# A change to a kernel

A Trainium2 kernel in raw Bass. Each change is traced through the code before it is run; then its result is given, and at the end why.

## The inputs

From the reference program:

~~~python
kernel_name = 'mk_conv_attn_hybrid_d2_conv_nhwc1024_r4_ac42e3'
~~~

The reference program's inputs, by name, type and shape:

~~~text
x: float32 [16, 16, 16, 256]
L0_conv_t: float32 [16]
L0_conv_weights1: float32 [16, 16, 16, 2]
L0_conv_ke_weights: float32 [4, 8, 32]
L0_conv_ke_bias: float32 [1, 1, 32]
L1_attn_W_q: float32 [256, 256]
L1_attn_W_k: float32 [256, 256]
L1_attn_W_v: float32 [256, 256]
L1_attn_W_o: float32 [256, 256]
L1_ffn_router_w: float32 [256, 8]
L1_ffn_w_fc: float32 [8, 256, 1024]
L1_ffn_w_proj: float32 [8, 1024, 256]
~~~

## The kernel

This version passes the check below. Parts that the changes do not touch are left out, as marked.

~~~python
from contextlib import ExitStack
import numpy as np
import concourse.bass as bass
from concourse import mybir
F32 = mybir.dt.float32
BF16 = mybir.dt.bfloat16
F32R = mybir.dt.float32r
I32 = mybir.dt.int32
ALU = mybir.AluOpType
ACT = mybir.ActivationFunctionType
AX_X = mybir.AxisListType.X
P = 128
B, HT, WI, D = 16, 16, 16, 256
TOK = B * HT * WI
SEQ = HT * WI
NT = TOK // P
DH = D // P
MODES = 16
MC = 2 * MODES
NG = WI * MC // P
HEADS, MIDCH = 4, 32
CHUNKS = 4
CB = B // CHUNKS
CT = CB * DH
GN_EPS, LN_EPS = 1e-5, 1e-5
E, DFF = 8, 1024
FC = DFF // P
PICKS = 2
PAIRS = B // 2
EARLY_PAIRS = PAIRS - 2
PT = NT // PAIRS
WHERE = 64
GS = 256
GROUPS = (TOK * PICKS - E) // GS + E
ROW_W, ROW_ID = D, D + E
ROW = D + E + 1
REGION = TOK + GS
LATE = 3
LATE_BEHIND = 3, 5, 7
assert LATE_BEHIND[-1] < TOK // GS
IDLE_ROW = E * REGION
MASKED = -2.0 ** 100
MAGIC = 1.5 * 2.0 ** 23
TWO_PI = 2.0 * np.pi
PI_LOW = 3.1415925
def two_pi_parts():
    parts, rest = [], TWO_PI
    for _ in range(3):
        step = 2.0 ** (np.floor(np.log2(rest)) - 8)
        parts.append(float(np.floor(rest / step) * step))
        rest -= parts[-1]
    return parts + [float(np.float32(rest))]
TIME_PARTS = (P, P, 3, HT)
CONV_PARTS = (NG * WI * 2, NG * WI * 2, 3 * MC, DH * MC, P, 2)
ATTN_PARTS = (P, P, 2 * P, 2 * PT * E, DH * E)
def split(a, parts):
    ends = np.cumsum(parts)
    return [a[:, int(end - n):int(end)] for end, n in zip(ends, parts)]
def constants():
# ... lines 60 to 64 left out
    idft = np.stack([np.cos(angle.T) * weight, -np.sin(angle.T) * weight], axis=1).reshape(MC, D)
# ... lines 66 to 70 left out
    masks = np.tile(masks, (4, 1, 1))
# ... lines 72 to 76 left out
    angles = np.stack([np.tile(freqs, 2), np.repeat([1.0, 0.0], half), np.repeat([0.0, 1.0], half)], axis=1)
# ... lines 78 to 81 left out
    experts = np.stack([np.tile(E - np.arange(E), (P, PT, 1)), np.tile(REGION * np.arange(E), (P, PT, 1))], axis=1)
# ... lines 83 to 89 left out
def hybrid_block(nc, x_tok_d, x_ch_d, time_in_d, conv_in_d, w_in_d, attn_in_d, w_ffn_d, c_ident_d, c_idft_d, c_fill_d,
                 c_ids_d, c_numbers_d, out_d, slots_d):
    with ExitStack() as ctx:
        start = -(-nc.sbuf_base // 32) * 32
        ctx.enter_context(nc.sbuf_tensor("arena", [P, nc.sbuf_usable_end - start - 64], mybir.dt.uint8))
        filled = {}
        def place(area, name, shape, dt=F32):
            at = filled.setdefault(area, AREAS[area][0])
            size = -(-int(np.prod(shape[1:])) * 4 // 32) * 32
            assert at + size <= AREAS[area][1], (area, name)
            filled[area] = at + size
            return nc.alloc_sbuf_tensor_at(name, shape, dt, offset=start + at)
        EXPERT = (DH * DFF + FC * D) * 4
        SENT_BYTES = 6912
        end = (nc.sbuf_usable_end - start - 64) // 32 * 32
        weights_at = end - E * EXPERT
        AREAS = {
# ... lines 107 to 113 left out
        def at(name, shape, dt=F32):
            return place("attention", name, shape, dt)
        def cv(name, shape, dt=F32):
            return place("conv", name, shape, dt)
        def ff(name, shape, dt=F32):
            return place("ffn", name, shape, dt)
        def ps(name):
            return ctx.enter_context(nc.psum_tensor(name, [P, 512], F32))
        def sem(name):
            return ctx.enter_context(nc.semaphore(name))
# ... lines 124 to 129 left out
        add_id = place("always", "add_id", [P, 2], I32)
        xc = cv("xc", [P, DH, TOK])
        time_in = cv("time_in", [MIDCH, sum(TIME_PARTS)])
        temb_rw, temb_iw, angles, t_row = split(time_in[:, :], TIME_PARTS)
        conv_in = cv("conv_in", [P, sum(CONV_PARTS)])
        mixr_w, mixi_w, masks, dft, group, bias = split(conv_in[:, :], CONV_PARTS)
        mixr_w, mixi_w = (a.rearrange("p (g o c) -> p g o c", g=NG, o=WI) for a in (mixr_w, mixi_w))
        masks = masks.rearrange("p (n m) -> p n m", n=3)
        dft = dft.rearrange("p (h m) -> p h m", h=DH)
        idft = cv("idft", [MC, D])
        w_in = cv("w_in", [P, 4, DH, D])
        wq, wk, wv, wo_t = (w_in[:, n] for n in range(4))
        mix_r = cv("mix_r", [P, NG, WI, MODES, 2])
        mix_i = cv("mix_i", [P, NG, WI, MODES, 2])
        mix_abs = cv("mix_abs", [P, WI, MODES, 2])
        sq = cv("sq", [P, NG * WI, 2])
        wsq = cv("wsq", [P, NG * WI])
        wabs = cv("wabs", [P, NG * WI])
        wabs_sum = cv("wabs_sum", [P, WI])
        ang = cv("ang", [MIDCH, 4, HT])
        emb = cv("emb", [MIDCH, HT])
        temb = cv("temb", [P, 2, HT])
        tsq = cv("tsq", [P, 2, HT])
        tpow = cv("tpow", [P, HT])
        tabs = cv("tabs", [P, HT])
        inv = cv("inv", [P, NG * HT])
        gst = cv("gst", [P, CHUNKS, CT, 6])
        gmv = cv("gmv", [P, CHUNKS, CT, 2])
        ggm = cv("ggm", [P, CHUNKS, CT, 2])
        gsq = cv("gsq", [P, CHUNKS, CT])
        gvar = cv("gvar", [P, CHUNKS, CT])
        gsd = cv("gsd", [P, CHUNKS, CT])
        grs = cv("grs", [P, CHUNKS, CT])
        gnb = cv("gnb", [P, CHUNKS, CT])
        zr = at("zr", [P, NG, B, HT])
        zi = at("zi", [P, NG, B, HT])
        x = at("x", [P, NT, D])
        power = at("power", [P, 4])
        attn_in = at("attn_in", [P, sum(ATTN_PARTS)])
        ident_in, causal, counting, experts, router = split(attn_in[:, :], ATTN_PARTS)
        counting = counting.rearrange("p (n q) -> p n q", n=2)
        experts = experts.rearrange("p (n t e) -> p n t e", n=2, t=PT)
        router = router.rearrange("p (h e) -> p h e", h=DH)
        causal_16 = at("causal_16", [P, P], BF16)
        ident_16 = at("ident_16", [P, P], BF16)
        spec_parts = at("spec_parts", [3 * MC, SEQ], F32R)
        idft_parts = at("idft_parts", [3 * MC, D], F32R)
        ids = place("sent", "ids", [P, NT], I32)
        fill = place("sent", "fill", [P, 2, ROW])
        spec = at("spec", [MC, TOK])
        qk_w = at("qk_w", [P, DH, D])
        vo_w = at("vo_w", [P, DH, D])
        st = at("st", [P, 4, 6])
        mv = at("mv", [P, 4, 2])
        rs = at("rs", [P, 4])
        xn = at("xn", [P, 2, D])
        xn2 = at("xn2", [P, 2, D])
        xn2_kept = at("xn2_kept", [P, NT, D])
        row = [place("sent", f"row{n}", [P, 2, ROW]) for n in range(2)]
        xn_t = at("xn_t", [P, DH, SEQ])
        xn2_t = at("xn2_t", [P, DH, SEQ])
        g_t = at("g_t", [P, DH, SEQ])
        v_b = at("v_b", [P, 2, D])
        p_b = at("p_b", [P, 3 * P])
# ... lines 194 to 209 left out
        before = at("before", [P, PT, E])
# ... lines 211 to 230 left out
        y = ff("y", [P, 2, D])
        psT1, psT2, psG, psV, psS, psP, psO, psI = banks = [ps(n) for n in (
            "psT1", "psT2", "psG", "psV", "psS", "psP", "psO", "psI")]
        ld_emb, ld_qkvo, ld_conv, ld_attn, ld_ident, ld_idft = (
            sem(n) for n in ("ld_emb", "ld_qkvo", "ld_conv", "ld_attn", "ld_ident", "ld_idft"))
        ld_x = [sem("ld_x_first"), sem("ld_x_rest")]
        ld_xc = [sem(f"ld_xc{c}") for c in range(CHUNKS)]
        emb_step, emb_ready, sin_ready, temb_mm, temb_step, temb_ready = (
            sem(n) for n in ("emb_step", "emb_ready", "sin_ready", "temb_mm", "temb_step", "temb_ready"))
        mix_built, wabs_step, wabs_ready, norm_mm, inv_step, inv_ready = (
            sem(n) for n in ("mix_built", "wabs_step", "wabs_ready", "norm_mm", "inv_step", "inv_ready"))
        qkvo_mm, qkvo_ready = sem("qkvo_mm"), sem("qkvo_ready")
        gn_step, gn_stats, gn_mm, gn_var, gn_sd, gn_rs, gn_done, gn_done_dve = (
            sem(n) for n in ("gn_step", "gn_stats", "gn_mm", "gn_var", "gn_sd", "gn_rs", "gn_done", "gn_done_dve"))
        dft_mm, z_ready, mix_mm, spec_ready = (sem(n) for n in ("dft_mm", "z_ready", "mix_mm", "spec_ready"))
        idft_step, idft_ready = sem("idft_step"), sem("idft_ready")
        spec_upper, spec_upper_act, idft_mm, x1_ready, xn_ready = (
            sem(n) for n in ("spec_upper", "spec_upper_act", "idft_mm", "x1_ready", "xn_ready"))
        stats_ready, mv_ready, var_ready, rs_ready = (
            [sem(f"{n}{norm}") for norm in (1, 2)] for n in ("stats_ready", "mv_ready", "var_ready", "rs_ready"))
        t1_mm, xnt_ready, g_mm, gt_ready, v_mm, v_ready, s_mm = (
            sem(n) for n in ("t1_mm", "xnt_ready", "g_mm", "gt_ready", "v_mm", "v_ready", "s_mm"))
        mask_ready, nmax_ready, probs_ready, pt_mm, pt_ready, pv_mm, rinv_ready = (
            sem(n) for n in ("mask_ready", "nmax_ready", "probs_ready", "pt_mm", "pt_ready", "pv_mm", "rinv_ready"))
        x2_ready, xn2_ready, t2_mm, xn2t_ready, r_mm, logits_ready = (
            sem(n) for n in ("x2_ready", "xn2_ready", "t2_mm", "xn2t_ready", "r_mm", "logits_ready"))
        power_ready = sem("power_ready")
        ld_route, ld_numbers, row_ready, pick_step, ones_ready = (
            sem(n) for n in ("ld_route", "ld_numbers", "row_ready", "pick_step", "ones_ready"))
        pool_passed, dve_passed, sp_passed, act_passed = (
            sem(n) for n in ("pool_passed", "dve_passed", "sp_passed", "act_passed"))
        kept, top_step, gap_ready, ratio_ready, weights_ready, picked_ready, before_ready = (
            sem(n) for n in ("kept", "top_step", "gap_ready", "ratio_ready", "weights_ready", "picked_ready", "before_ready"))
        where_mm, where_read, slot_step, slot_ready, row_filled, x2_stored = (
            sem(n) for n in ("where_mm", "where_read", "slot_step", "slot_ready", "row_filled", "x2_stored"))
        scattered = [sem("scattered_even"), sem("scattered_odd")]
        spec_lower = sem("spec_lower")
        wabs_summed, exp_loaded = sem("wabs_summed"), sem("exp_loaded")
        need_step, slots_complete, late_ready = sem("need_step"), sem("slots_complete"), sem("late_ready")
        rows_ready = sem("rows_ready")
        counts_mm, plan_step, plan_ready, filled_up, idle_stored = (
            sem(n) for n in ("counts_mm", "plan_step", "plan_ready", "filled_up", "idle_stored"))
        ld_w = sem("ld_w")
        xg_loaded, xg_t_mm, x_hi_ready, x_lo_ready, meta_read, up_mm, gelu_done, h_hi_ready, h_ready = (
            sem(n) for n in ("xg_loaded", "xg_t_mm", "x_hi_ready", "x_lo_ready", "meta_read", "up_mm", "gelu_done", "h_hi_ready", "h_ready"))
        fc_hi_ready, fc_lo_ready, pj_hi_ready, pj_lo_ready, down_mm, y_ready, id_ready, y_added = (
            sem(n) for n in ("fc_hi_ready", "fc_lo_ready", "pj_hi_ready", "pj_lo_ready", "down_mm", "y_ready", "id_ready", "y_added"))
        def gn_tile(c, n):
            at = (c * CB + n // DH) * SEQ
            return xc[:, n % DH, at:at + SEQ]
        def on(b):
            return not isinstance(b, int) or 0 <= b < B
        def later(b):
            return not isinstance(b, int) or b > 0
        def weights_in(eng, e):
            if e:
                eng.wait_ge(ld_w, 16 * e)
            eng.dma_start(w_ffn[:, (e + LATE) % E, :], w_ffn_d[e]).then_inc(ld_w, 16)
        def slots_there(eng):
            for half in range(2):
                eng.wait_ge(scattered[half], SENT * PAIRS)
            eng.wait_ge(filled_up, 16 * E)
        def load_group(eng, g):
            at_row = eng.value_load(table[0:1, 1, bass.ds(g, 1)], min_val=0, max_val=IDLE_ROW)
            eng.dma_start(xg[:, :, :], slots_d[bass.ds(at_row, GS)].rearrange("(s p) r -> p s r", p=P)).then_inc(xg_loaded, 16)
        def after_attention(eng):
            eng.wait_ge(x2_stored, 16 * (B + 1))
            eng.wait_ge(row_filled, B)
            eng.wait_ge(counts_mm, 1)
            eng.wait_ge(plan_ready, 2)
            eng.wait_ge(late_ready, 1)
        SENT = 16 * 2 * PICKS
        NORM_TILES = slice(0, 2), slice(2, 4)
        def slots_of(j):
            return slot_last if isinstance(j, int) and j == PAIRS - 1 else slot
        def g_on(g):
            return not isinstance(g, int) or 0 <= g < GROUPS
        def run_groups(eng, body):
            body(0, 0)
            pairs = (GROUPS - 2) // 2
            with eng.Fori(0, pairs) as i:
                body(i * 2 + 1, 1)
                body(i * 2 + 2, 0)
            for g in range(1 + 2 * pairs, GROUPS):
                body(g, g % 2)
        def on_pair(j):
            return not isinstance(j, int) or 0 <= j < PAIRS
        def run_attention(eng, body):
            for k in range(-1, 5):
                body(k, k % 2, (k - 4) // 2)
            with eng.Fori(0, (B - 8) // 2) as i:
                body(i * 2 + 5, 1, i)
                body(i * 2 + 6, 0, i + 1)
            for k in range(B - 3, B + 5):
                body(k, k % 2, (k - 4) // 2)
        block = ctx.enter_context(nc.Block())
        @block.sync
        def _(sp):
# ... lines 329 to 336 left out
            sp.dma_start(ident[:, :], c_ident_d).then_inc(ld_ident, 16)
            sp.dma_start(idft[:, :], c_idft_d).then_inc(ld_idft, 16)
            for n, at in enumerate((slice(0, NT // 4), slice(NT // 4, NT))):
                sp.dma_start(x[:, at, :], x_tok_d.rearrange("(n p) d -> p n d", p=P)[:, at, :]).then_inc(ld_x[n], 16)
# ... lines 341 to 352 left out
            with sp.Fori(0, B) as b:
                sp.wait_ge(x2_ready, b * 2 + 2)
                sp.dma_start(out_d[bass.ds(b * SEQ, SEQ)].rearrange("(s p) d -> p s d", p=P),
                             x[:, bass.ds(b * 2, 2), :]).then_inc(x2_stored, 16)
            sp.wait_ge(plan_ready, 2)
            for e in range(E):
# ... lines 359 to 378 left out
        def _(pool):
            nc.gpsimd.memset(power[:, :], -0.5).then_inc(power_ready, 1)
            pool.wait_ge(power_ready, 1)
            pool.sem_inc(slots_complete, 1)
            pool.wait_ge(ld_conv, 16)
            for src, dst, m in ((mixr_w, mix_r, 0), (mixi_w, mix_i, 1)):
                for g in range(NG):
                    nc.gpsimd.tensor_tensor(
                        dst[:, g], src[:, g].unsqueeze(2).broadcast_to([P, WI, MODES, 2]),
                        masks[:, m].rearrange("p (a x c) -> p a x c", a=1, c=2).broadcast_to([P, WI, MODES, 2]),
                        ALU.mult).then_inc(mix_built, 1)
            pool.wait_ge(wabs_summed, 1)
            nc.gpsimd.tensor_tensor(
                mix_abs[:, :], wabs_sum[:, :].rearrange("p (o x c) -> p o x c", x=1, c=1).broadcast_to([P, WI, MODES, 2]),
                masks[:, 2].rearrange("p (a x c) -> p a x c", a=1, c=2).broadcast_to([P, WI, MODES, 2]),
                ALU.mult).then_inc(mix_built, 1)
            def gate():
                pool.sem_inc(pool_passed, 1)
            def rsqrt(b, norm):
                t = NORM_TILES[norm]
                pool.wait_ge(var_ready[norm], b + 1)
                nc.gpsimd.tensor_tensor(rs[:, t], rs[:, t], power[:, t], ALU.pow).then_inc(rs_ready[norm], 1)
            def split_spec(b):
                this = spec[:, bass.ds(b * SEQ, SEQ)]
                pool.wait_ge(idft_mm, b)
                gate()
                nc.gpsimd.tensor_copy(spec_parts[0:MC, :], this).then_inc(spec_upper, 1)
                pool.wait_ge(spec_upper, b + 1)
                gate()
                nc.gpsimd.tensor_tensor(spec_parts[2 * MC:, :], this, spec_parts[0:MC, :].bitcast(F32),
                                        ALU.subtract).then_inc(spec_lower, 1)
                pool.wait_ge(spec_lower, b + 1)
                gate()
            def scatter(b, half, j):
                pool.wait_ge(row_filled, b + 1)
                pool.wait_ge(weights_ready, j + 1)
                gate()
                tiles = slice(2 * half, 2 * half + 2)
                to = slots_of(j)
                nc.gpsimd.tensor_copy(row[half][:, :, ROW_W:ROW_W + E], weights[:, tiles, :]).then_inc(row_ready, 1)
                nc.gpsimd.tensor_copy(row[half][:, :, ROW_ID].bitcast(I32), ids[:, bass.ds(b * 2, 2)]).then_inc(row_ready, 1)
                pool.wait_ge(row_ready, b * 2 + 2)
                pool.wait_ge(slot_ready, j + 1)
                gate()
                for s in range(2):
                    t = 2 * half + s
                    for n in range(PICKS):
                        nc.gpsimd.indirect_dma_start(
                            slots_d, bass.IndirectOffsetOnAxis(ap=to[:, n, t:t + 1], axis=0), row[half][:, s, :],
                            None).then_inc(scattered[half], 16)
            def pool_slot(k, odd, j):
                if on(k + 1):
                    rsqrt(k + 1, 0)
                if on(k + 2):
                    split_spec(k + 2)
                if on(k - 1):
                    rsqrt(k - 1, 1)
                if on(k - 5):
                    scatter(k - 5, 0 if odd else 1, j if odd else j - 1)
            pool.wait_ge(ld_route, 16 * 2)
            run_attention(pool, pool_slot)
            def add(g):
                if later(g):
                    pool.wait_ge(y_added, g * 32)
                pool.wait_ge(meta_read, g * 2 + 2)
                gate()
                nc.gpsimd.tensor_copy(add_id[:, :], slot_id[:, bass.ds(g, 1), :]).then_inc(id_ready, 1)
                pool.wait_ge(y_ready, g * 2 + 2)
                pool.wait_ge(id_ready, g + 1)
                gate()
                for s in range(2):
                    nc.gpsimd.indirect_dma_start(
                        out_d, bass.IndirectOffsetOnAxis(ap=add_id[:, s:s + 1], axis=0), y[:, s, :], None,
                        compute_op=ALU.add).then_inc(y_added, 16)
            def proj_lower(g):
                e = pool.value_load(table[0:1, 0, bass.ds(g, 1)], min_val=0, max_val=E - 1)
                for a in range(2):
                    pool.wait_ge(pj_hi_ready, g * 2 + a + 1)
                    nc.gpsimd.tensor_tensor(
                        pj_lo[:, 4 * a:4 * a + 4, :],
                        w_ffn[:, bass.ds(e, 1), (2 + a) * DFF:(3 + a) * DFF].rearrange("p a (c d) -> p (a c) d", d=D),
                        pj_hi[:, 4 * a:4 * a + 4, :].bitcast(F32), ALU.subtract).then_inc(pj_lo_ready, 1)
            after_attention(pool)
            slots_there(pool)
# ... lines 463 to 471 left out
        def _(act):
# ... lines 473 to 488 left out
            for n, (w, bank) in enumerate(((qk_w, psS), (vo_w, psP))):
                act.wait_ge(qkvo_mm, n + 1)
                nc.scalar.activation(w[:, :, :], bank[:, :], ACT.Copy).then_inc(qkvo_ready, 1)
            def copy(out, src, done, **kw):
                nc.scalar.activation(out, src, ACT.Copy, **kw).then_inc(done, 1)
            def normed_in(b):
                act.wait_ge(t1_mm, b + 1)
                if later(b):
                    act.wait_ge(s_mm, b)
                copy(xn_t[:, :, :], psT1[:, :], xnt_ready)
            def keys_in(b):
                act.wait_ge(g_mm, b + 1)
                copy(g_t[:, :, :], psG[:, :], gt_ready, scale=float(D) ** -0.5)
            def router_in(b):
                act.wait_ge(t2_mm, b + 1)
                if later(b):
                    act.wait_ge(r_mm, b)
                copy(xn2_t[:, :, :], psT2[:, :], xn2t_ready)
            def keep(b):
                act.wait_ge(xn2_ready, b * 2 + 2)
                copy(xn2_kept[:, bass.ds(b * 2, 2), :], xn2[:, :, :], kept)
            def probs_out(b):
                act.wait_ge(pt_mm, b + 1)
                if later(b):
                    act.wait_ge(pv_mm, b)
                copy(p_t[:, :], psP[:, 0:3 * P], pt_ready)
            def values(b):
                act.wait_ge(v_mm, b + 1)
                if later(b):
                    act.wait_ge(pv_mm, b)
                copy(v_b[:, :, :], psV[:, :], v_ready)
            def pick_ratio(j):
                act.wait_ge(gap_ready, j + 1)
                if later(j):
                    act.wait_ge(weights_ready, j)
                nc.scalar.activation(ratio[:, :], gap[:, :], ACT.Exp).then_inc(ratio_ready, 1)
            def fill_row(b, half, j):
                act.wait_ge(kept, b + 1)
                if later(j):
                    act.wait_ge(scattered[half], j * SENT)
                copy(row[half][:, :, 0:D], xn2_kept[:, bass.ds(b * 2, 2), :], row_filled)
            def softmax(b):
                act.wait_ge(nmax_ready, b + 1)
                if later(b):
                    act.wait_ge(pt_mm, b)
                    act.wait_ge(rinv_ready, b)
                nc.scalar.activation(p_b[:, 0:P], psS[:, 0:P], ACT.Exp, bias=nmax[:, 0:1],
                                     accum_out=rsum[:, 0:1]).then_inc(probs_ready, 1)
                nc.scalar.activation(p_b[:, P:3 * P], psS[:, P:3 * P], ACT.Exp, bias=nmax[:, 1:2],
                                     accum_out=rsum[:, 1:2]).then_inc(probs_ready, 1)
            def upper_spec(b):
                act.wait_ge(idft_mm, b)
                copy(spec_parts[MC:2 * MC, :], spec[:, bass.ds(b * SEQ, SEQ)], spec_upper_act)
            def act_slot(k, odd, j):
                if odd and on_pair(j):
                    pick_ratio(j)
                if on(k):
                    normed_in(k)
                if on(k - 1):
                    softmax(k - 1)
                if on(k - 1):
                    probs_out(k - 1)
                if on(k - 2):
                    router_in(k - 2)
                if on(k):
                    keys_in(k)
                if on(k - 2):
                    keep(k - 2)
                if on(k + 2):
                    upper_spec(k + 2)
                if on(k):
                    values(k)
                if on(k - 5):
                    fill_row(k - 5, 0 if odd else 1, j if odd else j - 1)
            run_attention(act, act_slot)
            def expert_of(g):
                return act.value_load(table[0:1, 0, bass.ds(g, 1)], min_val=0, max_val=E - 1)
            def fc_upper(g, par):
                e = expert_of(g)
                landed = act.value_load(table[0:1, 2, bass.ds(g, 1)], min_val=16, max_val=16 * E)
                if not isinstance(g, int) or g > 1:
                    act.wait_ge(up_mm, g * 4 - 4)
                act.wait_ge(ld_w, landed)
                for a in range(DH):
                    copy(fc_hi[par][:, a, :], w_ffn[:, bass.ds(e, 1), a * DFF:(a + 1) * DFF].rearrange("p a f -> p (a f)"),
                         fc_hi_ready)
            def proj_upper(g, a):
                e = expert_of(g)
                if later(g):
                    act.wait_ge(down_mm, g * 2 + a - 1)
                copy(pj_hi[:, 4 * a:4 * a + 4, :],
                     w_ffn[:, bass.ds(e, 1), (2 + a) * DFF:(3 + a) * DFF].rearrange("p a (c d) -> p (a c) d", d=D),
                     pj_hi_ready)
            def x_upper(g):
                act.wait_ge(xg_t_mm, g + 1)
                if later(g):
                    act.wait_ge(up_mm, g * 4)
                copy(x_hi[:, :, :], psS[:, :], x_hi_ready)
            def gelu(g, c):
                act.wait_ge(up_mm, g * 4 + c + 1)
                if c >= 2 or later(g):
                    act.wait_ge(h_ready, g * 4 + c - 1)
                nc.scalar.activation(h[:, c % 2, :, :], banks[c][:, :], ACT.Gelu).then_inc(gelu_done, 1)
            def outputs(g):
                act.wait_ge(down_mm, g * 2 + 2)
                if later(g):
                    act.wait_ge(y_added, g * 32)
                for s, bank in enumerate((psP, psO)):
                    nc.scalar.activation(y[:, s, :], bank[:, 0:D], ACT.Copy,
                                         scale=slot_w[:, bass.ds(g, 1), s]).then_inc(y_ready, 1)
            def act_group(g, par):
                if g_on(g + 1):
# ... lines 601 to 632 left out
        def _(dve):
            steps = [0]
            def link(ins):
                steps[0] += 1
                ins.then_inc(emb_step, 1)
                dve.wait_ge(emb_step, steps[0])
            v = nc.vector
            def alone(s, value):
                dve.wait_ge(s, value)
                dve.sem_inc(dve_passed, 1)
# ... lines 643 to 668 left out
            def gn_link(ins):
                gn_steps[0] += 1
                ins.then_inc(gn_step, 1)
                dve.wait_ge(gn_step, gn_steps[0])
            def gn_statistics(c):
                dve.wait_ge(ld_xc[c], 16)
                for n in range(CT):
                    ins = v.bn_stats(gst[:, c, n, :], gn_tile(c, n))
                gn_link(ins)
            def gn_moments(c):
                for n in range(CT):
                    ins = v.bn_aggr(gmv[:, c, n, :], gst[:, c, n, :])
                gn_link(ins)
                mean, var = gmv[:, c, :, 0], gmv[:, c, :, 1]
                gn_link(v.tensor_tensor(gsq[:, c, :], mean, mean, ALU.mult))
                v.tensor_tensor(var, var, gsq[:, c, :], ALU.add).then_inc(gn_stats, 1)
            def gn_variance(c):
                dve.wait_ge(gn_mm, c + 1)
                gn_link(v.tensor_copy(ggm[:, c, :, :], psO[:, 0:2 * CT]))
                gn_link(v.tensor_tensor(gsq[:, c, :], ggm[:, c, :, 0], ggm[:, c, :, 0], ALU.mult))
                gn_link(v.tensor_tensor(gvar[:, c, :], ggm[:, c, :, 1], gsq[:, c, :], ALU.subtract))
                v.tensor_scalar(gvar[:, c, :], gvar[:, c, :], GN_EPS, None, ALU.add).then_inc(gn_var, 1)
            def gn_scale(c):
                dve.wait_ge(gn_sd, c + 1)
                gn_link(v.reciprocal(grs[:, c, :], gsd[:, c, :]))
                v.scalar_tensor_tensor(gnb[:, c, :], ggm[:, c, :, 0], -1.0, grs[:, c, :], ALU.mult, ALU.mult).then_inc(gn_rs, 1)
# ... lines 695 to 705 left out
            dve.wait_ge(norm_mm, 1)
            v.tensor_scalar(inv[:, :], psI[:, 0:NG * HT], 1e-12, 1.0, ALU.add, ALU.max).then_inc(inv_step, 1)
            dve.wait_ge(inv_step, 1)
            v.reciprocal(inv[:, :], inv[:, :]).then_inc(inv_ready, 1)
            gn_scale(CHUNKS - 1)
            dve.wait_ge(gn_rs, CHUNKS)
            for n in range(CT // 2, CT):
                tile = gn_tile(CHUNKS - 1, n)
                v.tensor_scalar(tile, tile, ggm[:, CHUNKS - 1, n, 0:1], grs[:, CHUNKS - 1, n:n + 1], ALU.subtract,
                                ALU.mult).then_inc(gn_done_dve, 1)
            dve.wait_ge(ld_attn, 16)
            v.tensor_copy(causal_16[:, :], causal).then_inc(mask_ready, 1)
            v.tensor_copy(ident_16[:, :], ident_in).then_inc(mask_ready, 1)
            dve.wait_ge(ld_idft, 16)
            v.tensor_copy(idft_parts[0:MC, :], idft[:, :]).then_inc(idft_step, 1)
            v.tensor_copy(idft_parts[2 * MC:, :], idft[:, :]).then_inc(idft_ready, 1)
            dve.wait_ge(idft_step, 1)
            v.tensor_tensor(idft_parts[MC:2 * MC, :], idft[:, :], idft_parts[0:MC, :].bitcast(F32),
                            ALU.subtract).then_inc(idft_ready, 1)
            for g in range(NG):
                dve.wait_ge(dft_mm, g + 1)
                for z, c in ((zr, 0), (zi, 1)):
                    v.tensor_tensor(z[:, g, :, :], banks[g][:, 0:B * HT],
                                    temb[:, c:c + 1, :].broadcast_to([P, B, HT]), ALU.mult).then_inc(z_ready, 1)
            dve.wait_ge(inv_ready, 1)
            for o in range(WI):
                og, j = o // 4, o % 4
                if j == 0:
                    dve.wait_ge(mix_mm, og + 1)
                rows = slice(32 * j, 32 * j + 32)
                v.tensor_tensor(spec[:, :].rearrange("p (b t o) -> p b t o", b=B, o=WI)[:, :, :, o],
                                banks[4 + og][rows, 0:B * HT],
                                inv[rows, og * HT:(og + 1) * HT].unsqueeze(1).broadcast_to([32, B, HT]),
                                ALU.mult).then_inc(spec_ready, 1)
            def tiles_of(b):
                return x[:, bass.ds(b * 2, 2), :]
            def conv_out(b):
                dve.wait_ge(idft_mm, b + 1)
                v.tensor_tensor(tiles_of(b), psI[:, :], tiles_of(b), ALU.add).then_inc(x1_ready, 1)
            def sums_inverse(b):
                dve.wait_ge(probs_ready, b * 2 + 2)
                v.reciprocal(rinv[:, :], rsum[:, :]).then_inc(rinv_ready, 1)
            def attn_out(b):
                dve.wait_ge(pv_mm, b + 1)
                dve.wait_ge(rinv_ready, b + 1)
                rows = tiles_of(b)
                for s in range(2):
                    v.scalar_tensor_tensor(rows[:, s, :], psO[:, s * D:(s + 1) * D], rinv[:, s:s + 1], rows[:, s, :],
                                           ALU.mult, ALU.add).then_inc(x2_ready, 1)
            def variances(b, norm):
                t = NORM_TILES[norm]
                alone(stats_ready[norm], b + 1)
                for n in range(t.start, t.stop):
                    ins = v.bn_aggr(mv[:, n, :], st[:, n, :])
                ins.then_inc(mv_ready[norm], 1)
                dve.wait_ge(mv_ready[norm], b + 1)
                v.tensor_scalar(rs[:, t], mv[:, t, 1], LN_EPS, None, ALU.add).then_inc(var_ready[norm], 1)
            def normed(b, first, out, ready):
                rows = tiles_of(b)
                for s in range(2):
                    n = first + s
                    v.tensor_scalar(out[:, s, :], rows[:, s, :], mv[:, n, 0:1], rs[:, n:n + 1],
                                    ALU.subtract, ALU.mult).then_inc(ready, 1)
            def highest(b):
                dve.wait_ge(s_mm, b + 1)
                if later(b):
                    dve.wait_ge(probs_ready, b * 2)
                v.tensor_reduce(nmax[:, 0:1], psS[:, 0:P], AX_X, ALU.max, negate=True)
                v.tensor_reduce(nmax[:, 1:2], psS[:, P:3 * P], AX_X, ALU.max, negate=True).then_inc(nmax_ready, 1)
            def wide(a):
                return a.unsqueeze(2).broadcast_to([P, PT, E])
            def logits_in(b, half, where_too):
                dve.wait_ge(r_mm, b + 1)
                if where_too is not None:
                    dve.wait_ge(where_mm, where_too + 1)
                v.tensor_copy(logits[:, 2 * half:2 * half + 2, :], psT2[:, 0:2 * E]).then_inc(logits_ready, 1)
            def pick(j):
                STEPS = 11
                count = [0]
                def then(ins):
                    count[0] += 1
                    ins.then_inc(top_step, 1)
                    dve.wait_ge(top_step, j * STEPS + count[0])
                left = logits[:, :, :]
                dve.wait_ge(logits_ready, j * 2 + 2)
                for n in range(PICKS):
                    then(v.tensor_reduce(best[:, n, :], left, AX_X, ALU.max))
# ... lines 793 to 799 left out
                if later(j):
                    dve.wait_ge(ratio_ready, j)
                v.tensor_tensor(gap[:, :], best[:, 1, :], best[:, 0, :], ALU.subtract).then_inc(gap_ready, 1)
                assert count[0] == STEPS
            def count_picks(j):
# ... lines 805 to 814 left out
            def weigh(j):
                STEPS = 5
                count = [0]
                def then(ins):
                    count[0] += 1
                    ins.then_inc(pick_step, 1)
                    dve.wait_ge(pick_step, j * STEPS + count[0])
# ... lines 822 to 833 left out
            def find_slots(j):
                dve.wait_ge(where_mm, j + 1)
                v.tensor_tensor(where[:, :, :], psT2[:, WHERE:WHERE + PT * E], experts[:, 1], ALU.add).then_inc(where_read, 1)
                dve.wait_ge(where_read, j + 1)
                for n in range(PICKS):
# ... lines 839 to 847 left out
            def need_of_first():
                v.tensor_scalar(need[:, :], where[:, 0, 0:1], float(GS), -1.0,
                                ALU.is_ge, ALU.mult).then_inc(need_step, 1)
                dve.wait_ge(need_step, 1)
                v.tensor_scalar(need[:, :], need[:, :], 2.0, None, ALU.add).then_inc(need_step, 1)
                dve.wait_ge(need_step, 2)
                v.tensor_copy(first_need[:, :], need[:, :]).then_inc(need_step, 1)
            def dve_slot(k, odd, j):
# ... lines 856 to 868 left out
                if on_pair(j):
                    if odd:
                        weigh(j)
                    else:
                        pick(j)
                if on(k + 1):
                    dve.wait_ge(rs_ready[0], k + 2)
                    if later(k + 1):
                        dve.wait_ge(t1_mm, k + 1)
                    normed(k + 1, 0, xn, xn_ready)
                if on(k - 1):
                    attn_out(k - 1)
                    rows = tiles_of(k - 1)
                    for s in range(2):
                        alone(x2_ready, k * 2 + s - 1)
                        ins = v.bn_stats(st[:, 2 + s, :], rows[:, s, :])
                    ins.then_inc(stats_ready[1], 1)
                    variances(k - 1, 1)
                if on(k):
                    highest(k)
                if on(k - 2):
                    logits_in(k - 2, odd, j if odd and on_pair(j) else None)
                if on_pair(j):
                    if odd:
                        find_slots(j)
                        if isinstance(j, int) and j == EARLY_PAIRS:
                            need_of_first()
                    else:
                        count_picks(j)
                if on(k - 1):
                    dve.wait_ge(rs_ready[1], k)
                    if later(k - 1):
                        dve.wait_ge(t2_mm, k - 1)
                        dve.wait_ge(kept, k - 1)
                    normed(k - 1, 2, xn2, xn2_ready)
            dve.wait_ge(spec_ready, WI)
            v.tensor_copy(spec_parts[0:MC, :], spec[:, 0:SEQ]).then_inc(spec_upper, 1)
            v.tensor_copy(spec_parts[MC:2 * MC, :], spec[:, 0:SEQ]).then_inc(spec_upper_act, 1)
            dve.wait_ge(spec_upper, 1)
            v.tensor_tensor(spec_parts[2 * MC:, :], spec[:, 0:SEQ], spec_parts[0:MC, :].bitcast(F32),
                            ALU.subtract).then_inc(spec_lower, 1)
            dve.wait_ge(ld_x[0], 16)
            run_attention(dve, dve_slot)
            plan_steps = [0]
            def step(ins):
                plan_steps[0] += 1
                ins.then_inc(plan_step, 1)
                dve.wait_ge(plan_step, plan_steps[0])
            n_slots, n_groups, ends, ones = counts[:, 0], counts[:, 1], counts[:, 2], counts[:, 3]
            step(v.tensor_tensor(before[:, 0], before[:, PT - 1], picked[:, PT - 1], ALU.add))
# ... lines 919 to 951 left out
            def expert_of(g):
                return dve.value_load(table[0:1, 0, bass.ds(g, 1)], min_val=0, max_val=E - 1)
            def lower(out, whole, upper, done):
                v.tensor_tensor(out, whole, upper.bitcast(F32), ALU.subtract).then_inc(done, 1)
            def fc_lower(g, par):
                e = expert_of(g)
                for a in range(DH):
                    dve.wait_ge(fc_hi_ready, g * 2 + a + 1)
                    lower(fc_lo[par][:, a, :], w_ffn[:, bass.ds(e, 1), a * DFF:(a + 1) * DFF].rearrange("p a f -> p (a f)"),
                          fc_hi[par][:, a, :], fc_lo_ready)
            def x_lower(g):
                dve.wait_ge(x_hi_ready, g + 1)
                lower(x_lo[:, :, :], psS[:, :].rearrange("p (h n) -> p h n", h=DH), x_hi[:, :, :], x_lo_ready)
            def hidden(g, c):
                dve.wait_ge(gelu_done, g * 4 + c + 1)
                v.tensor_copy(h_hi[:, 2 * c:2 * c + 2, :], h[:, c % 2]).then_inc(h_hi_ready, 1)
                dve.wait_ge(h_hi_ready, g * 4 + c + 1)
                lower(h_lo[:, 2 * c:2 * c + 2, :], h[:, c % 2], h_hi[:, 2 * c:2 * c + 2, :], h_ready)
            def slot_meta(g):
                at = dve.value_load(table[0:1, 3, bass.ds(g, 1)], min_val=0, max_val=E - 1) + ROW_W
                alone(xg_loaded, g * 16 + 16)
                v.tensor_copy(slot_w[:, bass.ds(g, 1), :].rearrange("p a s -> p s a"), xg[:, :, bass.ds(at, 1)]).then_inc(meta_read, 1)
                v.tensor_copy(slot_id[:, bass.ds(g, 1), :].rearrange("p a s -> p s a"),
                              xg[:, :, ROW_ID:ROW_ID + 1].bitcast(I32)).then_inc(meta_read, 1)
# ... lines 976 to 993 left out
        def _(pe):
# ... lines 995 to 997 left out
            mm(psT1[:, 0:HT], temb_rw[:, :], emb[:, :], start=True, stop=True)
            mm(psT1[:, HT:2 * HT], temb_iw[:, :], emb[:, :], start=True, stop=True).then_inc(temb_mm, 1)
            pe.wait_ge(ld_conv, 16)
            def group_means(c):
                pe.wait_ge(gn_stats, c + 1)
                if c:
                    pe.wait_ge(gn_var, c)
                mm(psO[:, 0:2 * CT], group[:, :], gmv[:, c, :, :], start=True, stop=True).then_inc(gn_mm, 1)
            def fold(w, m, bank):
                for a in range(DH):
                    for e in range(DH):
                        ins = mm(bank[:, a * D:(a + 1) * D], w[:, e, a * P:(a + 1) * P], m[:, e, :],
                                 start=(e == 0), stop=(e == DH - 1))
                ins.then_inc(qkvo_mm, 1)
# ... lines 1012 to 1039 left out
            for og in range(NG):
                for g in range(NG):
                    for n, (w, z) in enumerate(((mix_r, zr), (mix_i, zi))):
                        if og == 0:
                            pe.wait_ge(z_ready, 2 * g + n + 1)
                        ins = mm(banks[4 + og][:, 0:B * HT],
                                 w[:, g, og * 4:(og + 1) * 4].rearrange("p o x c -> p (o x c)"),
                                 z[:, g].rearrange("p b t -> p (b t)"), start=(g == 0 and n == 0),
                                 stop=(g == NG - 1 and n == 1))
                ins.then_inc(mix_mm, 1)
            pe.wait_ge(ld_attn, 16)
            pe.wait_ge(ld_ident, 16)
            pe.wait_ge(idft_ready, 2)
            def idft_of(b):
                pe.wait_ge(spec_upper_act, b + 1)
                pe.wait_ge(spec_lower, b + 1)
                if later(b):
                    pe.wait_ge(x1_ready, b)
                for s in range(2):
                    ins = mm(psI[:, s * D:(s + 1) * D], spec_parts[:, s * P:(s + 1) * P], idft_parts[:, :], start=True, stop=True)
                ins.then_inc(idft_mm, 1)
            def transposes(b, rows, bank, ready, done, bank_read, pairs_read=None):
                pe.wait_ge(ready, b * 2 + 2)
                if later(b):
                    pe.wait_ge(bank_read, b)
                if pairs_read is not None:
                    pe.wait_ge(where_read, pairs_read)
                for hh in range(DH):
                    for s in range(2):
                        ins = nc.tensor.transpose(bank[:, hh * SEQ + s * P:hh * SEQ + (s + 1) * P],
                                                  rows[:, s, hh * P:(hh + 1) * P], ident[:, :])
                ins.then_inc(done, 1)
            def query_keys(b):
                pe.wait_ge(xnt_ready, b + 1)
                if later(b):
                    pe.wait_ge(gt_ready, b)
                for a in range(DH):
                    for hh in range(DH):
                        ins = mm(psG[:, a * SEQ:(a + 1) * SEQ], qk_w[:, hh, a * P:(a + 1) * P], xn_t[:, hh, :],
                                 start=(hh == 0), stop=(hh == DH - 1))
                ins.then_inc(g_mm, 1)
            def values(b):
                pe.wait_ge(xnt_ready, b + 1)
                if later(b):
                    pe.wait_ge(v_ready, b)
                for s in range(2):
                    for hh in range(DH):
                        ins = mm(psV[:, s * D:(s + 1) * D], xn_t[:, hh, s * P:(s + 1) * P], vo_w[:, hh, :],
                                 start=(hh == 0), stop=(hh == DH - 1))
                ins.then_inc(v_mm, 1)
            def route(b):
                pe.wait_ge(xn2t_ready, b + 1)
                for s in range(2):
                    for hh in range(DH):
                        ins = mm(psT2[:, s * E:(s + 1) * E], xn2_t[:, hh, s * P:(s + 1) * P],
                                 router[:, hh, :], start=(hh == 0), stop=(hh == DH - 1))
                ins.then_inc(r_mm, 1)
            def count_before(j):
                pe.wait_ge(before_ready, (j + 1) * (PT + 1))
                mm(psT2[:, WHERE:WHERE + PT * E], counting[:, 0, :], picked[:, :, :], start=True, stop=False)
                mm(psT2[:, WHERE:WHERE + PT * E], counting[:, 1, :], before[:, :, :], start=False, stop=True).then_inc(where_mm, 1)
            def scores(b):
                pe.wait_ge(gt_ready, b + 1)
# ... lines 1103 to 1112 left out
            def probs_t(b):
                pe.wait_ge(probs_ready, b * 2 + 2)
                if later(b):
                    pe.wait_ge(pt_ready, b)
                for n in range(3):
                    ins = nc.tensor.transpose(psP[:, n * P:(n + 1) * P], p_b[:, n * P:(n + 1) * P], ident[:, :])
                ins.then_inc(pt_mm, 1)
            def attend(b):
                pe.wait_ge(pt_ready, b + 1)
                pe.wait_ge(v_ready, b + 1)
                if later(b):
                    pe.wait_ge(x2_ready, b * 2)
                mm(psO[:, 0:D], p_t[:, 0:P], v_b[:, 0, :], start=True, stop=True)
                mm(psO[:, D:2 * D], p_t[:, P:2 * P], v_b[:, 0, :], start=True, stop=False)
                mm(psO[:, D:2 * D], p_t[:, 2 * P:3 * P], v_b[:, 1, :], start=False, stop=True).then_inc(pv_mm, 1)
            def pe_slot(k, odd, j):
                if isinstance(k, int) and k == 0:
                    fold(wv, wo_t, psP)
                    pe.wait_ge(qkvo_ready, 2)
                if on(k + 1):
                    idft_of(k + 1)
                if on(k):
                    transposes(k, xn, psT1, xn_ready, t1_mm, xnt_ready)
                if on(k):
                    query_keys(k)
                if on(k - 1):
                    probs_t(k - 1)
                if on(k - 2):
                    transposes(k - 2, xn2, psT2, xn2_ready, t2_mm, logits_ready, None if odd or not on_pair(j - 1) else j)
                if on(k - 2):
                    route(k - 2)
                if odd and on_pair(j):
                    count_before(j)
                if on(k - 1):
                    attend(k - 1)
                if on(k):
                    values(k)
                    scores(k)
# ... lines 1151 to 1156 left out
            pe.wait_ge(where_read, PAIRS)
            mm(psS[:, 0:E], counting[:, 1, :], before[:, 0], start=True, stop=True).then_inc(counts_mm, 1)
            def three(w_hi, w_lo, m_hi, m_lo):
                return (w_hi, m_hi), (w_hi, m_lo), (w_lo, m_hi)
# ... lines 1161 to 1198 left out
            def pe_group(g, par):
                up(g, par)
                if g_on(g + 1):
                    x_transposes(g + 1)
                down(g)
# ... lines 1204 to 1212 left out
    def rows(a):
        return np.ascontiguousarray(a.transpose(0, 2, 3, 1, 4).reshape(NG, P, WI, 2).transpose(1, 0, 2, 3))
# ... lines 1215 to 1237 left out
def kernel(**inputs):
# ... lines 1239 to 1242 left out
    for name, a in laid_out(inputs).items():
        a = np.ascontiguousarray(a)
        arrays["in_" + name] = a
        args.append(nc.dram_tensor("in_" + name, a.shape, mybir.dt.from_np(a.dtype), kind="ExternalInput").ap())
    args.append(nc.dram_tensor("out", (TOK + GS, D), F32, kind="ExternalOutput").ap())
    args.append(nc.dram_tensor("slots", (IDLE_ROW + GS, ROW), F32, kind="Internal").ap())
# ... lines 1249 to 1252 left out
~~~

## The check

Each version is built for the chip and then run in the instruction-level simulator with its race detector on. The run must end, and the outputs must be finite and agree with the reference within bounds. A version can fail by a data race, a semaphore race, a deadlock, NaN or inf, wrong values, a read of memory that it has not written, or a refusal by the build. The simulator fills memory that was never written with NaN and refuses most reads of bytes that still belong to an earlier tile.

## Change 1, to the kernel above

~~~diff
--- before.py
+++ after.py
@@ -136,7 +136,6 @@
         mixr_w, mixi_w = (a.rearrange("p (g o c) -> p g o c", g=NG, o=WI) for a in (mixr_w, mixi_w))
         masks = masks.rearrange("p (n m) -> p n m", n=3)
         dft = dft.rearrange("p (h m) -> p h m", h=DH)
-        idft = cv("idft", [MC, D])
         w_in = cv("w_in", [P, 4, DH, D])
         wq, wk, wv, wo_t = (w_in[:, n] for n in range(4))
         mix_r = cv("mix_r", [P, NG, WI, MODES, 2])
@@ -172,13 +171,13 @@
         router = router.rearrange("p (h e) -> p h e", h=DH)
         causal_16 = at("causal_16", [P, P], BF16)
         ident_16 = at("ident_16", [P, P], BF16)
-        spec_parts = at("spec_parts", [3 * MC, SEQ], F32R)
-        idft_parts = at("idft_parts", [3 * MC, D], F32R)
+        idft = at("idft", [MC, D])
         ids = place("sent", "ids", [P, NT], I32)
         fill = place("sent", "fill", [P, 2, ROW])
         spec = at("spec", [MC, TOK])
         qk_w = at("qk_w", [P, DH, D])
         vo_w = at("vo_w", [P, DH, D])
+        spec_b = at("spec_b", [MC, SEQ])
         st = at("st", [P, 4, 6])
         mv = at("mv", [P, 4, 2])
         rs = at("rs", [P, 4])
@@ -243,9 +242,8 @@
         gn_step, gn_stats, gn_mm, gn_var, gn_sd, gn_rs, gn_done, gn_done_dve = (
             sem(n) for n in ("gn_step", "gn_stats", "gn_mm", "gn_var", "gn_sd", "gn_rs", "gn_done", "gn_done_dve"))
         dft_mm, z_ready, mix_mm, spec_ready = (sem(n) for n in ("dft_mm", "z_ready", "mix_mm", "spec_ready"))
-        idft_step, idft_ready = sem("idft_step"), sem("idft_ready")
-        spec_upper, spec_upper_act, idft_mm, x1_ready, xn_ready = (
-            sem(n) for n in ("spec_upper", "spec_upper_act", "idft_mm", "x1_ready", "xn_ready"))
+        spec_copied, idft_mm, x1_ready, xn_ready = (
+            sem(n) for n in ("spec_copied", "idft_mm", "x1_ready", "xn_ready"))
         stats_ready, mv_ready, var_ready, rs_ready = (
             [sem(f"{n}{norm}") for norm in (1, 2)] for n in ("stats_ready", "mv_ready", "var_ready", "rs_ready"))
         t1_mm, xnt_ready, g_mm, gt_ready, v_mm, v_ready, s_mm = (
@@ -264,7 +262,6 @@
         where_mm, where_read, slot_step, slot_ready, row_filled, x2_stored = (
             sem(n) for n in ("where_mm", "where_read", "slot_step", "slot_ready", "row_filled", "x2_stored"))
         scattered = [sem("scattered_even"), sem("scattered_odd")]
-        spec_lower = sem("spec_lower")
         wabs_summed, exp_loaded = sem("wabs_summed"), sem("exp_loaded")
         need_step, slots_complete, late_ready = sem("need_step"), sem("slots_complete"), sem("late_ready")
         rows_ready = sem("rows_ready")
@@ -398,17 +395,10 @@
                 t = NORM_TILES[norm]
                 pool.wait_ge(var_ready[norm], b + 1)
                 nc.gpsimd.tensor_tensor(rs[:, t], rs[:, t], power[:, t], ALU.pow).then_inc(rs_ready[norm], 1)
-            def split_spec(b):
-                this = spec[:, bass.ds(b * SEQ, SEQ)]
+            def copy_spec(b):
                 pool.wait_ge(idft_mm, b)
                 gate()
-                nc.gpsimd.tensor_copy(spec_parts[0:MC, :], this).then_inc(spec_upper, 1)
-                pool.wait_ge(spec_upper, b + 1)
-                gate()
-                nc.gpsimd.tensor_tensor(spec_parts[2 * MC:, :], this, spec_parts[0:MC, :].bitcast(F32),
-                                        ALU.subtract).then_inc(spec_lower, 1)
-                pool.wait_ge(spec_lower, b + 1)
-                gate()
+                nc.gpsimd.tensor_copy(spec_b[:, :], spec[:, bass.ds(b * SEQ, SEQ)]).then_inc(spec_copied, 1)
             def scatter(b, half, j):
                 pool.wait_ge(row_filled, b + 1)
                 pool.wait_ge(weights_ready, j + 1)
@@ -430,7 +420,7 @@
                 if on(k + 1):
                     rsqrt(k + 1, 0)
                 if on(k + 2):
-                    split_spec(k + 2)
+                    copy_spec(k + 2)
                 if on(k - 1):
                     rsqrt(k - 1, 1)
                 if on(k - 5):
@@ -536,9 +526,6 @@
                                      accum_out=rsum[:, 0:1]).then_inc(probs_ready, 1)
                 nc.scalar.activation(p_b[:, P:3 * P], psS[:, P:3 * P], ACT.Exp, bias=nmax[:, 1:2],
                                      accum_out=rsum[:, 1:2]).then_inc(probs_ready, 1)
-            def upper_spec(b):
-                act.wait_ge(idft_mm, b)
-                copy(spec_parts[MC:2 * MC, :], spec[:, bass.ds(b * SEQ, SEQ)], spec_upper_act)
             def act_slot(k, odd, j):
                 if odd and on_pair(j):
                     pick_ratio(j)
@@ -546,16 +533,14 @@
                     normed_in(k)
                 if on(k - 1):
                     softmax(k - 1)
+                if on(k - 2):
+                    router_in(k - 2)
                 if on(k - 1):
                     probs_out(k - 1)
-                if on(k - 2):
-                    router_in(k - 2)
                 if on(k):
                     keys_in(k)
                 if on(k - 2):
                     keep(k - 2)
-                if on(k + 2):
-                    upper_spec(k + 2)
                 if on(k):
                     values(k)
                 if on(k - 5):
@@ -716,12 +701,6 @@
             dve.wait_ge(ld_attn, 16)
             v.tensor_copy(causal_16[:, :], causal).then_inc(mask_ready, 1)
             v.tensor_copy(ident_16[:, :], ident_in).then_inc(mask_ready, 1)
-            dve.wait_ge(ld_idft, 16)
-            v.tensor_copy(idft_parts[0:MC, :], idft[:, :]).then_inc(idft_step, 1)
-            v.tensor_copy(idft_parts[2 * MC:, :], idft[:, :]).then_inc(idft_ready, 1)
-            dve.wait_ge(idft_step, 1)
-            v.tensor_tensor(idft_parts[MC:2 * MC, :], idft[:, :], idft_parts[0:MC, :].bitcast(F32),
-                            ALU.subtract).then_inc(idft_ready, 1)
             for g in range(NG):
                 dve.wait_ge(dft_mm, g + 1)
                 for z, c in ((zr, 0), (zi, 1)):
@@ -884,8 +863,6 @@
                         ins = v.bn_stats(st[:, 2 + s, :], rows[:, s, :])
                     ins.then_inc(stats_ready[1], 1)
                     variances(k - 1, 1)
-                if on(k):
-                    highest(k)
                 if on(k - 2):
                     logits_in(k - 2, odd, j if odd and on_pair(j) else None)
                 if on_pair(j):
@@ -901,12 +878,10 @@
                         dve.wait_ge(t2_mm, k - 1)
                         dve.wait_ge(kept, k - 1)
                     normed(k - 1, 2, xn2, xn2_ready)
+                if on(k):
+                    highest(k)
             dve.wait_ge(spec_ready, WI)
-            v.tensor_copy(spec_parts[0:MC, :], spec[:, 0:SEQ]).then_inc(spec_upper, 1)
-            v.tensor_copy(spec_parts[MC:2 * MC, :], spec[:, 0:SEQ]).then_inc(spec_upper_act, 1)
-            dve.wait_ge(spec_upper, 1)
-            v.tensor_tensor(spec_parts[2 * MC:, :], spec[:, 0:SEQ], spec_parts[0:MC, :].bitcast(F32),
-                            ALU.subtract).then_inc(spec_lower, 1)
+            v.tensor_copy(spec_b[:, :], spec[:, 0:SEQ]).then_inc(spec_copied, 1)
             dve.wait_ge(ld_x[0], 16)
             run_attention(dve, dve_slot)
             plan_steps = [0]
@@ -1049,14 +1024,13 @@
                 ins.then_inc(mix_mm, 1)
             pe.wait_ge(ld_attn, 16)
             pe.wait_ge(ld_ident, 16)
-            pe.wait_ge(idft_ready, 2)
+            pe.wait_ge(ld_idft, 16)
             def idft_of(b):
-                pe.wait_ge(spec_upper_act, b + 1)
-                pe.wait_ge(spec_lower, b + 1)
+                pe.wait_ge(spec_copied, b + 1)
                 if later(b):
                     pe.wait_ge(x1_ready, b)
                 for s in range(2):
-                    ins = mm(psI[:, s * D:(s + 1) * D], spec_parts[:, s * P:(s + 1) * P], idft_parts[:, :], start=True, stop=True)
+                    ins = mm(psI[:, s * D:(s + 1) * D], spec_b[:, s * P:(s + 1) * P], idft[:, :], start=True, stop=True)
                 ins.then_inc(idft_mm, 1)
             def transposes(b, rows, bank, ready, done, bank_read, pairs_read=None):
                 pe.wait_ge(ready, b * 2 + 2)
@@ -1133,12 +1107,12 @@
                     idft_of(k + 1)
                 if on(k):
                     transposes(k, xn, psT1, xn_ready, t1_mm, xnt_ready)
+                if on(k - 2):
+                    transposes(k - 2, xn2, psT2, xn2_ready, t2_mm, logits_ready, None if odd or not on_pair(j - 1) else j)
                 if on(k):
                     query_keys(k)
                 if on(k - 1):
                     probs_t(k - 1)
-                if on(k - 2):
-                    transposes(k - 2, xn2, psT2, xn2_ready, t2_mm, logits_ready, None if odd or not on_pair(j - 1) else j)
                 if on(k - 2):
                     route(k - 2)
                 if odd and on_pair(j):
~~~

### Trace

1. The hunks in the diff's order.
- `idft` leaves area "conv".
- `spec_parts` and `idft_parts` (F32R, 96 partitions) go. `idft` and `spec_b` (F32, 32 partitions) enter "attention".
- Semaphores `idft_step`, `idft_ready`, `spec_upper`, `spec_upper_act` and `spec_lower` go. `spec_copied` is new.
- Pool: `split_spec` becomes `copy_spec`.
- ACT: `upper_spec` goes, and `router_in(k - 2)` moves ahead of `probs_out(k - 1)`.
- DVE: the splitting of `idft` goes, `highest(k)` moves to the end of the slot, and the split of batch 0 becomes one copy.
- PE: waits on `ld_idft` and `spec_copied`, fp32 operands into `psI`, and `transposes(k - 2)` into `psT2` ahead of `query_keys(k)`.

2. Space. `place` takes bytes per partition. Removed from "attention": 256*4 + 256*4 = 2048. Added: 1024 + 1024 = 2048. The sum is unchanged, and "conv" loses 1024. The tiles between the two insertions (`spec`, `qk_w`, `vo_w`) shift by 1024 within their own area. Conv tiles after `idft` shift down by 1024. The `AREAS` lines are left out, so how expert weights overlay "conv" cannot be read.

3. Who writes `idft` before its first read? `sp.dma_start(idft[:, :], c_idft_d).then_inc(ld_idft, 16)` writes through the Python name, so it follows the move. PE now has `pe.wait_ge(ld_idft, 16)`, and the full 16 means all data landed. Could conv data share those bytes? `zr`, `x` and `spec` are in "attention" and are written while conv tiles are live (`zr` beside `mix_r`), so the visible use needs the areas apart. The `ffn` tiles come after a wait for `x2_stored` at 16*17, which is past the last idft matmul.

4. Operands of the new matmul. The stationary operand is `spec_b[:, s*128:(s+1)*128]`, K=32, M=128. The moving one is `idft[:, :]`, K=32, N=256. Both are F32, both start at partition 0, and the output is `psI[:, s*256:(s+1)*256]`, 1 KiB of a 2 KiB bank. Each is a single group with `start=True, stop=True`. The second start clears written-bits of the bank, but the first group is complete and clearing touches no data. The mathematical value is spec.T @ idft. The old form summed hi*hi + hi*lo + lo*hi to approximate it, so plain fp32 gives no less accuracy.

5. `spec_copied` and `spec_b` by hand.
- b=0: DVE waits `spec_ready` 16, copies `spec[:, 0:SEQ]`, and the count becomes 1. PE in slot k=-1 runs `idft_of(0)`: waits 1, and `idft_mm` becomes 1.
- b=1: pool slot k=-1 calls `copy_spec(1)`: waits `idft_mm` 1, so PE has finished reading `spec_b`, then writes it, count 2. PE slot 0: `idft_of(1)` waits 2 and `x1_ready` 1.
- b=9 (slot 7): pool waits `idft_mm` 9, count 10. PE slot 8 waits 10.
- b=15 (slot 13): waits 15, count 16. PE slot 14 waits 16.

Can two increments of `spec_copied` be in flight together? Each one is preceded by `idft_mm` b, which needs the previous count. The DVE increment and the first pool increment are therefore strictly ordered.

6. Does Pool see a written `spec`? Pool has no wait on `spec_ready`. Its `idft_mm` 1 comes from PE after `spec_copied` 1, and DVE issued that copy after `dve.wait_ge(spec_ready, WI)`, so all 16 writes are behind it. The same chain protects `psI`: `idft_of(0)` writes the bank that was `banks[7]`, whose reads end with `spec_ready` 16, and the `inv` read precedes those.

7. Pool neighbours. The Trainium skill says Pool instructions are not a barrier between Q7 cores. `copy_spec` reads and writes partitions 0 to 31 at the same partitions, and the following `rsqrt(k - 1, 1)` touches `rs` and waits `var_ready`. No Pool instruction reads `spec_b`, and the removed closing wait was on the removed subtraction's own increment.

8. ACT without `upper_spec`. The lost wait is `idft_mm`. Which ACT instruction used it? `keep`, `values` and `fill_row` each wait their own producers (`xn2_ready`, `v_mm`, `kept`), and none touches `psI` or `spec`. `row` reuse waits `scattered`. Nothing printed leans on it.

9. Bank `psT2` with the earlier transposes. In slot k PE writes it for b=k-2 after `xn2_ready` 2k-2 and `logits_ready` k-2. In slot 6, b=4: `logits_ready` 4 means `logits_in(3)` of DVE slot 5 has read, and that even slot with j=1 also waits `where_read` 1, the read made in slot 5. In an odd slot the last `where` read was already waited for one slot earlier. `route(k-2)` waits `xn2t_ready` k-1, so ACT has finished reading the bank. In an odd slot `count_before` writes columns 64 on, while DVE's `logits_in` waits `where_mm` before reading. No reader overlaps a writer.

10. Does the new PE wait close a cycle? PE slot k needs `xn2_ready` from DVE slot k-1. That `normed(k-2)` needs `t2_mm` k-2 (PE slot k-1), `kept` k-2 (ACT slot k-1) and `rs_ready[1]` (Pool slot k-1). Pool there needs `idft_mm` k+1, from `idft_of(k)` at the head of PE slot k-1. All belong to slot k-1. First trip k=2: `xn2_ready` 2 from DVE slot 1, where `later(0)` is false. Last trip k=17: `xn2_ready` 32 from DVE slot 16.

11. ACT order. In slot k `router_in(k-2)` needs `t2_mm` k-1, which PE now issues before `g_mm` and `pt_mm`, and `r_mm` k-2 from slot k-1. `probs_out(k-1)` needs `pt_mm` k. PE's `probs_t(k-1)` needs `probs_ready` 2k from `softmax(k-1)`, which precedes both ACT calls. `route(k-2)` follows `probs_t`, and `router_in` is not waiting for this slot's `route`. No cycle.

12. `highest(k)` at the slot's end. It waits `s_mm` k+1 and `probs_ready` 2k. Is there something earlier in DVE slot k that needs `nmax_ready` k+1? `attn_out(k-1)` needs `pv_mm` k, which traces to `softmax(k-1)` and `nmax_ready` k, from slot k-1. `normed(k-1)` needs `kept` k-1 from ACT after `keys_in(k)`, which needs only PE's `query_keys(k)`. `softmax(k)` sits in ACT slot k+1. So the move delays the maximum without a loop. `nmax` reuse is still held by `probs_ready` 2k. The `scores` waits and the head of `dve_slot` are partly left out, so the `psS` write guard is unseen. The diff moves its DVE reader later, but `softmax` reads the same bank only after `nmax_ready`, so a guard on `probs_ready` covers both reads.

13. DVE neighbours after the moves. `highest` now follows `normed(k-1)`, which writes `xn2`, and it reads only `psS`. The next slot's writes to `mv` and `rs` are behind the reads of `normed` by DVE's wait on `stats_ready`, raised by a later `bn_stats`, and its writes to `st` are behind the reads of `bn_aggr` by the wait on `mv_ready`. The removed `idft` copies fed only their removed subtraction and PE, and PE's wait on `idft_ready` went with them.

14. Weighing. No fault is met in the printed lines. The riskiest new access is Pool overwriting single-buffered `spec_b`, closed by `pool.wait_ge(idft_mm, b)` against PE and by `pe.wait_ge(spec_copied, b + 1)` for the reader. The residual risk is the unseen `AREAS` overlay and the waits inside `scores`. The forecast is a pass.

Verdict before the run: it passes the check (chance of passing: 86 in 100).

### Result

The version passed the check.

## Why change 1 passed

A near version deadlocked:

~~~text
DeadlockException: Deadlock detected!
simulate(): machine quiescent with 10 timeline(s) still parked — deadlock:
  The program has branches, so an instruction said to be still to come may never run.
  Core 0: PE is stuck at I-3677 (EventSemaphore, just before kernel.py:1057): spec_upper_act (Sem141) is 1 and must be >= 2. Everything found on this core that adds to it has run; DVE I-2165 (TensorCopy, kernel.py:904) is the last in program order.
[cut]
~~~

From that version to this one (the hunks that bear on the fault; 7 others are left out):

~~~diff
--- before.py
+++ after.py
@@ -399,15 +396,8 @@
                 pool.wait_ge(var_ready[norm], b + 1)
                 nc.gpsimd.tensor_tensor(rs[:, t], rs[:, t], power[:, t], ALU.pow).then_inc(rs_ready[norm], 1)
-            def split_spec(b):
-                this = spec[:, bass.ds(b * SEQ, SEQ)]
+            def copy_spec(b):
                 pool.wait_ge(idft_mm, b)
                 gate()
-                nc.gpsimd.tensor_copy(spec_parts[0:MC, :], this).then_inc(spec_upper, 1)
-                pool.wait_ge(spec_upper, b + 1)
-                gate()
-                nc.gpsimd.tensor_tensor(spec_parts[2 * MC:, :], this, spec_parts[0:MC, :].bitcast(F32),
-                                        ALU.subtract).then_inc(spec_lower, 1)
-                pool.wait_ge(spec_lower, b + 1)
-                gate()
+                nc.gpsimd.tensor_copy(spec_b[:, :], spec[:, bass.ds(b * SEQ, SEQ)]).then_inc(spec_copied, 1)
             def scatter(b, half, j):
                 pool.wait_ge(row_filled, b + 1)
@@ -537,7 +527,4 @@
                 nc.scalar.activation(p_b[:, P:3 * P], psS[:, P:3 * P], ACT.Exp, bias=nmax[:, 1:2],
                                      accum_out=rsum[:, 1:2]).then_inc(probs_ready, 1)
-            def upper_spec(b):
-                act.wait_ge(idft_mm, b)
-                copy(spec_parts[MC:2 * MC, :], spec[:, bass.ds(b * SEQ, SEQ)], spec_upper_act)
             def act_slot(k, odd, j):
                 if odd and on_pair(j):
@@ -901,9 +882,5 @@
                     highest(k)
             dve.wait_ge(spec_ready, WI)
-            v.tensor_copy(spec_parts[0:MC, :], spec[:, 0:SEQ]).then_inc(spec_upper, 1)
-            v.tensor_copy(spec_parts[MC:2 * MC, :], spec[:, 0:SEQ]).then_inc(spec_upper_act, 1)
-            dve.wait_ge(spec_upper, 1)
-            v.tensor_tensor(spec_parts[2 * MC:, :], spec[:, 0:SEQ], spec_parts[0:MC, :].bitcast(F32),
-                            ALU.subtract).then_inc(spec_lower, 1)
+            v.tensor_copy(spec_b[:, :], spec[:, 0:SEQ]).then_inc(spec_copied, 1)
             dve.wait_ge(ld_x[0], 16)
             run_attention(dve, dve_slot)
@@ -1048,12 +1025,11 @@
             pe.wait_ge(ld_attn, 16)
             pe.wait_ge(ld_ident, 16)
-            pe.wait_ge(idft_ready, 2)
+            pe.wait_ge(ld_idft, 16)
             def idft_of(b):
-                pe.wait_ge(spec_upper_act, b + 1)
-                pe.wait_ge(spec_lower, b + 1)
+                pe.wait_ge(spec_copied, b + 1)
                 if later(b):
                     pe.wait_ge(x1_ready, b)
                 for s in range(2):
-                    ins = mm(psI[:, s * D:(s + 1) * D], spec_parts[:, s * P:(s + 1) * P], idft_parts[:, :], start=True, stop=True)
+                    ins = mm(psI[:, s * D:(s + 1) * D], spec_b[:, s * P:(s + 1) * P], idft[:, :], start=True, stop=True)
                 ins.then_inc(idft_mm, 1)
             def transposes(b, rows, bank, ready, done, bank_read, pairs_read=None):
~~~

The place most easily broken is the handover of each batch's spectrum to PE. Every increment that PE's wait needs must still be issued.

In this version one semaphore carries it. DVE's `v.tensor_copy(spec_b[:, :], spec[:, 0:SEQ]).then_inc(spec_copied, 1)` gives 1. Pool's `copy_spec(k + 2)`, still called in `pool_slot`, gives 2 to 16 for batches 1 to 15. `pe.wait_ge(spec_copied, b + 1)` asks for 1 to 16. `pool.wait_ge(idft_mm, b)` keeps Pool from overwriting `spec_b` before PE has read it.

The near version kept `pe.wait_ge(spec_upper_act, b + 1)`. It also kept the body of `upper_spec`, but the printed hunks remove only that definition and no call, and the message says that everything that adds to the semaphore has run, so `act_slot` there no longer called it. Only DVE's copy for batch 0 incremented `spec_upper_act`. The message agrees: the value is 1, must be 2, and everything that adds to it has run, the DVE TensorCopy I-2165 last. PE was stopped in `idft_of(1)`.

The starting kernel was protected by `if on(k + 2): upper_spec(k + 2)`. This version drops the call, the body and the wait together. The deciding rule, that a wait needs as many increments as it counts, comes from the code and the message.

The trace in hindsight. The forecast was right. Step 5 decided it, by pairing each `spec_copied` increment with its PE wait at b = 0, 1, 9 and 15; the recount agrees. Step 8 covered what left ACT with `upper_spec`, and steps 10 to 12 the moved blocks. Steps 2 and 3 rested on the left-out `AREAS` lines and on an inference that the areas lie apart; step 12 rested on the unseen waits in `scores`. The pass settles both doubts for the simulator only; a chip run is not run. The printed hunks from the near version change none of the reordered ACT, DVE and PE calls, and the printed part of its message names only `spec_upper_act`.

To carry over. When a producer on one engine is removed or merged into another's, list every increment of its semaphore, calls as well as definitions, and compare the count with each remaining wait from the second trip on.
